# A change to a kernel

A Trainium2 kernel in raw Bass for eight cores. Each change is traced through the code before it is run; then its result is given, and at the end why.

## The inputs

From the reference program:

~~~python
kernel_name = 'mk_seq_postln_d1_jaxref_1024_f4214c'
def setup_inputs(seed: int = 0):
    np.random.seed(seed)
    _w = jnp.asarray
    def _L0_attn_setup():
        import jax, jax.numpy as jnp
        import numpy as np
        INV_SQRT2 = 0.7071067811865476
        def _haar_wavedec(x, level):
            details = []
            a = x
            for _ in range(level):
                e, o = (a[:, :, 0::2, :], a[:, :, 1::2, :])
                details.append((e - o) * INV_SQRT2)
                a = (e + o) * INV_SQRT2
            return [a] + details[::-1]
        def _haar_idwt_step(a, d):
            e = (a + d) * INV_SQRT2
            o = (a - d) * INV_SQRT2
            B, H, Lh, Dh = a.shape
            return jnp.stack([e, o], axis=3).reshape(B, H, 2 * Lh, Dh)
        key = jax.random.key(seed)
        ks = jax.random.split(key, 6)
        B, L, D, H, M = (8, 4096, 1024, 16, 3)
        Dh = D // H
        return {'query': jax.random.normal(ks[0], (B, L, D), jnp.float32), 'W_qkv': jax.random.normal(ks[1], (3 * D, D), jnp.float32) * 0.02, 'b_qkv': jnp.zeros((3 * D,), jnp.float32), 'W_out': jax.random.normal(ks[2], (D, D), jnp.float32) * 0.02, 'b_out': jnp.zeros((D,), jnp.float32), 'weight_q': jax.random.normal(ks[3], (H, M, Dh), jnp.float32), 'weight_v': jax.random.normal(ks[4], (H, M, Dh), jnp.float32)}
    _L0_attn_in = _L0_attn_setup()
    def _L0_ffn_setup():
        import jax, jax.numpy as jnp
        import numpy as np
        DIM = 1024
        HIDDEN = 3072
        SCALE = 1.0 / 127.0
        def _dequant(w_int, dtype):
            return w_int.astype(dtype) * jnp.asarray(SCALE, dtype)
        key = jax.random.key(seed)
        k_x, k_g, k_u, k_d = jax.random.split(key, 4)
        x = jax.random.normal(k_x, (4, 2048, DIM), dtype=jnp.float32)
        w_gate = jax.random.randint(k_g, (HIDDEN, DIM), -127, 128, dtype=jnp.int32)
        w_up = jax.random.randint(k_u, (HIDDEN, DIM), -127, 128, dtype=jnp.int32)
        w_down = jax.random.randint(k_d, (DIM, HIDDEN), -127, 128, dtype=jnp.int32)
        return {'x': x, 'w_gate': w_gate, 'w_up': w_up, 'w_down': w_down}
    _L0_ffn_in = _L0_ffn_setup()
    _d = {
        "L0_attn_query": _L0_attn_in["query"],
        "L0_attn_W_qkv": _L0_attn_in["W_qkv"],
        "L0_attn_b_qkv": _L0_attn_in["b_qkv"],
        "L0_attn_W_out": _L0_attn_in["W_out"],
        "L0_attn_b_out": _L0_attn_in["b_out"],
        "L0_attn_weight_q": _L0_attn_in["weight_q"],
        "L0_attn_weight_v": _L0_attn_in["weight_v"],
        "L0_ffn_w_gate": _L0_ffn_in["w_gate"],
        "L0_ffn_w_up": _L0_ffn_in["w_up"],
        "L0_ffn_w_down": _L0_ffn_in["w_down"],
    }
    _x0 = _d["L0_attn_query"]
    _d["L0_attn_query"] = jax.random.normal(jax.random.fold_in(jax.random.key(seed), 1), (2, 8192, 1024), dtype=_x0.dtype)
    del _x0
    return _d
~~~

## The kernel

This version passes the check below. Parts that the changes do not touch are left out, as marked.

~~~python
import numpy as np
import concourse.bass as bass
import concourse.mybir as mybir
from concourse.bass_utils import run_bass_kernel_spmd
F32 = mybir.dt.float32
BF16 = mybir.dt.bfloat16
I32 = mybir.dt.int32
I8 = mybir.dt.int8
U8 = mybir.dt.uint8
AF = mybir.ActivationFunctionType
ALU = mybir.AluOpType
NCORES = 8
D = 1024
TOK = 2048
NCH = 8
NG = 4
TG = 512
HCN = 24
NQ = 12
S_DEQ = 1.0 / 127.0
S_DEQ2 = S_DEQ * S_DEQ
EPS = 1e-5
NT = 16
NY = 3
NINV = 6
NB = 32
# ... lines 27 to 29 left out
BLOCKS = ([(0, 0), (1, 0), (0, 1), (1, 1)] + [(c, u) for c in range(2, NCH) for u in (0, 1)]
          + [(c, u) for c in range(NCH) for u in (2, 3)])
def _tiles(ap_):
    return ap_.rearrange("p (t i) -> p t i", i=128)
def _wout_bank(t, n):
    return (4 if t <= 6 else (4, 0, 2)[t % 3]) + n
def _down_bank(t, n):
    return (4, 2, 0)[(t % 8) % 3] + n
GU_ORDER = ("M5g", "N2g", "M5u", "N2u", "M1g", "M3g", "Q4g", "M1u", "M7g", "N6g", "M3u", "Q4u", "M7u", "N6u")
GU_A = {"g": 6, "u": 2}
GU_B = {"g": 7, "u": 3}
GU_C = {"g": 4, "u": 0}
GU_D = {"g": 5, "u": 1}
HO = tuple(range(0, 11)) + tuple(range(12, 23)) + (11, 23)
def _gu_done(j, name):
    return 14 * j + GU_ORDER.index(name) + 1
def _build_nc():
    nc = bass.Bass("TRN2", target_bir_lowering=False)
    xn_d = nc.dram_tensor("xn", [TOK, D], F32, kind="ExternalInput").ap()
    wq_d = nc.dram_tensor("wq", [NCH, 128, 8 * 128], F32, kind="ExternalInput").ap()
    wv_d = nc.dram_tensor("wv", [NCH, 128, 8 * 128], F32, kind="ExternalInput").ap()
    wo_d = nc.dram_tensor("wo", [NCH, 128, D], F32, kind="ExternalInput").ap()
    wgu_d = nc.dram_tensor("wgu", [NQ, 128, 8 * 512], I8, kind="ExternalInput").ap()
    wd_d = nc.dram_tensor("wd", [128, HCN * D], I8, kind="ExternalInput").ap()
    wfeat_d = nc.dram_tensor("wfeat", [128, NCH * 6], F32, kind="ExternalInput").ap()
    biasp_d = nc.dram_tensor("biasp", [128, NCH * 2], F32, kind="ExternalInput").ap()
    bout_d = nc.dram_tensor("bout", [1, D], F32, kind="ExternalInput").ap()
    y_d = nc.dram_tensor("y", [TOK, D], F32, kind="ExternalOutput").ap()
    AB = 212800
    _resv = nc.alloc_sbuf_tensor("resv", [128, AB], U8)
    BASE = nc.lookup_mloc(_resv).addr
    def at32(name, off, n):
        return nc.alloc_sbuf_tensor_at(name, [128, n], F32, offset=BASE + off).ap()
    def at16(name, off, n):
        return nc.alloc_sbuf_tensor_at(name, [128, n], BF16, offset=BASE + off).ap()
    cons = at32("t_cons", 0, 16)
    bias = at32("t_bias", 64, 16)
# ... lines 67 to 78 left out
    wd = at16("t_wd", o_h + 49152, HCN * D)
# ... lines 80 to 84 left out
    x1n = at16("t_x1n", o_x1n, NT * D)
    xh = at16("t_xh", o_x1n, 2 * NCH * 1024).rearrange("p (s k t) -> p s k t", k=NCH, t=1024)
    o_w = o_x1n + 32768
    wslot = [at16("t_w0", o_w, 7168), at16("t_w1", o_w + 14336, 7168)]
    slab = at16("t_slab", o_w, 16 * 1024)
    o_t = o_w + 28672
    tx = [at16(f"t_tx{i}", o_t + 4096 * i, 2048).rearrange("p (k t) -> p k t", t=TG) for i in range(3)]
    qb = at16("t_q", o_t + 4096, 4 * TG)
    pr = at16("t_p", o_t + 8192, 2 * 1024)
    o_s = o_t + 12288
    sg = [at32(f"t_sg{i}", o_s + 2048 * i, TG) for i in range(4)]
    a2 = at16("t_a2", o_s, 256).rearrange("p (t i) -> p t i", i=32)
    a1 = at16("t_a1", o_s + 512, 512).rearrange("p (t i) -> p t i", i=64)
    wo = at16("t_wo", o_s + 4096, NCH * D)
    yb = at32("t_yb", o_s + 8192, NY * D)
    haar = at16("t_haar", o_s + 20480, 128)
    assert o_s + 20480 + 256 <= AB
    def xblk(kb, gi):
        return x1T[:, 4 * kb:4 * kb + 4, TG * gi:TG * (gi + 1)]
    x_form = {"M5": xblk(1, 1), "N2": xblk(0, 0), "M1": tx[0], "M3": tx[1], "Q4": tx[2],
              "M7": xblk(1, 0), "N6": xblk(0, 1)}
    w_at = {"M5": 0, "M3": 1, "Q4": 2, "N6": 3, "M7": 4, "N2": 5, "M1": 6}
    def part(j, i):
        o = D * ((1, 2, 0), (0, 1, 2))[j // NQ][i // 2] + TG * (i % 2)
        return yb[:, o:o + TG]
    def w_form(j, m, u):
        o = 1024 * w_at[m] + 512 * u
        return wslot[j % 2][:, o:o + 512]
    pb = [nc.alloc_psum_tensor(f"pb{i}", [128, 512], F32).ap() for i in range(8)]
    S = nc.alloc_semaphore
# ... lines 115 to 127 left out
    s_mix = S("mix_step")
# ... lines 129 to 131 left out
    s_y1 = S("y1")
    s_bn = S("bn_part")
# ... lines 134 to 142 left out
    s_gu = S("gate_up")
    s_p5 = S("m5_copy")
    s_cp = S("corner_copy")
    s_w = S("w_pre")
    s_z = S("z_copy")
    s_fin = S("gate_up_final")
    s_silu = S("silu")
    s_h = S("hidden")
    s_wd = S("wdload")
    s_dn = S("down")
    s_y2 = S("y2")
    s_yn = S("y_norm")
    s_yst = [S(f"ystore{i}") for i in range(NY)]
    def ybt(t):
        return yb[:, D * (t % NY):D * (t % NY + 1)]
    def xrt(t):
        return xr[:, D * t:D * (t + 1)]
    def xbft(t):
        return xbf[:, D * (t % 4):D * (t % 4 + 1)]
    def slabt(c, si):
        return slab[:, 1024 * (2 * c + si):1024 * (2 * c + si + 1)]
    def q_buf(b):
        return _tiles(qb[:, TG * (b % 4):TG * (b % 4 + 1)])
    def p_buf(c):
        return _tiles(pr[:, 1024 * (c % 2):1024 * (c % 2 + 1)])
    def sync_prog(e):
        def x_load(t):
            e.dma_start(out=xrt(t), in_=xn_d[128 * t:128 * (t + 1), :]).then_inc(s_x[t], 16)
# ... lines 171 to 199 left out
    def pool_prog(e):
        e.memset(cons[:, 0:1], EPS).then_inc(s_memset, 1)
        e.memset(cons[:, 2:3], -0.5).then_inc(s_half, 1)
        def slab_load(c):
            e.dma_start(out=slabt(c, 0), in_=wq_d[c]).then_inc(s_slab[2 * c], 16)
            e.dma_start(out=slabt(c, 1), in_=wv_d[c]).then_inc(s_slab[2 * c + 1], 16)
        def haar_diag(n, cols, pattern, off, sign):
            e.wait_ge(s_haar, n)
            e.affine_select(out=cols, in_=cols, pattern=pattern, compare_op=ALU.not_equal, fill=sign,
                            base=-off, channel_multiplier=1).then_inc(s_haar, 1)
        def wo_load(kk):
            e.dma_start(out=wo[:, D * kk:D * (kk + 1)], in_=wo_d[kk]).then_inc(s_wo[kk], 16)
        def bias_add(t):
            e.wait_ge(s_x[t], 16)
            e.wait_ge(s_cast, t + 1)
            e.dma_start(out=xrt(t), in_=bout_d.to_broadcast([128, D]),
                        accum_op=ALU.add).then_inc(s_xb[t], 16)
        def wgu_load(j):
            w = wslot[j % 2]
            if j < 2:
                e.wait_ge(s_proj, (48, 60)[j])
            else:
                e.wait_ge(s_gu, _gu_done(j - 2, "Q4u"))
            e.dma_start(out=w[:, 0:3072], in_=wgu_d[j % NQ][:, 0:3072]).then_inc(s_wgu[j % 2], 16)
            if j >= 2:
                e.wait_ge(s_gu, _gu_done(j - 2, "N6u"))
            e.dma_start(out=w[:, 3072:4096], in_=wgu_d[j % NQ][:, 3072:4096]).then_inc(s_wgu[j % 2], 16)
        def rstd_pool(L):
            e.wait_ge(s_ag, L + 1)
            e.tensor_scalar(out=rs[:, L % 2:L % 2 + 1], in0=mv[:, 2 * (L % 2) + 1:2 * (L % 2) + 2], scalar1=EPS,
                            scalar2=None, op0=ALU.add).then_inc(s_rs, 1)
            e.wait_ge(s_rs, 2 * L + 1)
            e.tensor_tensor(out=rs[:, L % 2:L % 2 + 1], in0=rs[:, L % 2:L % 2 + 1], in1=cons[:, 2:3],
                            op=ALU.pow).then_inc(s_rs, 1)
        slab_load(0)
        e.memset(haar, 0.0).then_inc(s_haar, 1)
        for k in range(2):
            haar_diag(1 + k, haar[:, 64:128], [[-1, 64]], 64 * k, 1.0 - 2.0 * k)
# ... lines 238 to 255 left out
        rstd_pool(11)
        def wd_load(q):
            e.wait_ge(s_wout, 2 * NT)
            if q < 2:
                e.wait_ge(s_x1, NT)
            e.dma_start(out=wd[:, 6 * D * q:6 * D * (q + 1)],
                        in_=wd_d[:, 6 * D * q:6 * D * (q + 1)]).then_inc(s_wd, 16)
        for j in range(2, 2 * NQ):
            wgu_load(j)
            if j in (4, 6, 8, 10):
                rstd_pool(10 + j // 2)
            if j in (2, 3):
                wd_load(j)
            elif j in (11, 12):
                wd_load(j - 11)
    def tensor_prog(e):
        def haar_mm(t):
            e.wait_ge(s_cast, t + 1)
            for i in range(2):
                k = 2 * t + i
                if k >= 4:
                    e.wait_ge(s_hev, k - 3)
                for kk in range(4):
                    f = 128 * (4 * i + kk)
                    mm = e.matmul(pb[4 + k % 4][:, 128 * kk:128 * (kk + 1)], xbft(t)[:, f:f + 128], haar,
                                  start=True, stop=True, skip_group_check=True)
                mm.then_inc(s_hm, 1)
        def proj(b):
            c, u = BLOCKS[b]
# ... lines 285 to 297 left out
        def wout_mm(t, n, ks):
            for kk in ks:
                mm = e.matmul(pb[_wout_bank(t, n)], mix[:, kk * TOK + 128 * t:kk * TOK + 128 * (t + 1)],
                              wo[:, D * kk + TG * n:D * kk + TG * (n + 1)],
                              start=(kk == 0), stop=(kk == 7), skip_group_check=True)
            return mm
# ... lines 304 to 347 left out
        def product(j, name):
            m, u = name[0:2], name[2]
            if m == "M5":
                bank, opens = GU_A[u], True
            elif m == "N2":
                bank, opens = GU_B[u], True
            elif m == "M3":
                bank, opens = GU_A[u], False
            elif m == "Q4":
                bank, opens = GU_B[u], False
            elif m == "N6":
                bank, opens = GU_D[u], False
            else:
                bank, opens = GU_C[u], False
            w = w_form(j, m, 0 if u == "g" else 1)
            x = x_form[m]
            for kk in range(4):
                mm = e.matmul(pb[bank], w[:, 128 * kk:128 * (kk + 1)], x[:, kk, :],
                              start=(opens and kk == 0), stop=(kk == 3), skip_group_check=True)
            mm.then_inc(s_gu, 1)
        def quad(j):
            hh, q = j // NQ, j % NQ
            if q == 0:
                e.wait_ge(s_x1D, 128 * (hh + 1))
                if hh == 1:
                    e.wait_ge(s_y2, 15)
            else:
                e.wait_ge(s_silu, 4 * j)
            e.wait_ge(s_wf, 3 * j + 2)
            product(j, "M5g")
            product(j, "N2g")
            if q == 0:
                if hh == 0:
                    e.wait_ge(s_y1, 30)
                else:
                    e.wait_ge(s_y2, 15)
            else:
                e.wait_ge(s_cp, 4 * j)
            product(j, "M5u")
            if q == 0 and hh == 1:
                e.wait_ge(s_y2, 16)
            product(j, "N2u")
            e.wait_ge(s_w, 2 * j + 1)
            e.wait_ge(s_wf, 3 * j + 3)
            if q == 0:
                e.wait_ge(s_xt, 5 * hh + 2)
            product(j, "M1g")
            product(j, "M3g")
            if q == 0:
                e.wait_ge(s_xt, 5 * hh + 3)
            product(j, "Q4g")
            e.wait_ge(s_w, 2 * j + 2)
            product(j, "M1u")
            if q == 0:
                e.wait_ge(s_xt, 5 * hh + 4)
            e.wait_ge(s_z, 2 * j + 1)
            product(j, "M7g")
            if q == 0:
                e.wait_ge(s_xt, 5 * hh + 5)
            product(j, "N6g")
            product(j, "M3u")
            product(j, "Q4u")
            e.wait_ge(s_z, 2 * j + 2)
            product(j, "M7u")
            product(j, "N6u")
        for hh in range(2):
            for q in range(NQ):
                quad(NQ * hh + q)
            if hh == 0:
                e.wait_ge(s_wd, 64)
            for tt in range(8):
                t = 8 * hh + tt
                for n in range(2):
                    if tt >= 3:
                        e.wait_ge(s_y2, 2 * (t - 3) + n + 1)
                    elif tt == 0 and n == 0:
                        e.wait_ge(s_silu, 4 * NQ * (hh + 1))
                    for i, hc in enumerate(HO):
                        if tt == 0 and n == 0:
                            if i == 0:
                                e.wait_ge(s_h, 4 * NQ * (hh + 1) - 4)
                            if i == HCN - 2:
                                e.wait_ge(s_h, 4 * NQ * (hh + 1))
                        mm = e.matmul(pb[_down_bank(t, n)],
                                      h[:, hc * 1024 + 128 * tt:hc * 1024 + 128 * (tt + 1)],
                                      wd[:, D * hc + TG * n:D * hc + TG * (n + 1)],
                                      start=(i == 0), stop=(i == HCN - 1))
                    mm.then_inc(s_dn, 1)
    def scalar_prog(e):
        def haar_evict(t):
            for i in range(2):
                k = 2 * t + i
                e.wait_ge(s_hm, k + 1)
                e.activation(out=xh[:, t // 8, 4 * i:4 * i + 4, 128 * (t % 8):128 * (t % 8 + 1)],
                             in_=_tiles(pb[4 + k % 4]), func=AF.Copy, bias=0.0, scale=1.0).then_inc(s_hev, 1)
        def q_evict(b):
            c = BLOCKS[b][0]
# ... lines 445 to 449 left out
            e.activation(out=dst[:, :, 0:16], in_=src[:, :, 0:16], func=AF.Identity,
                         bias=bq8[:, c:c + 1], scale=al3[:, c, 0:1]).then_inc(s_q, 1)
            e.activation(out=dst[:, :, 16:32], in_=src[:, :, 16:32], func=AF.Copy,
                         bias=0.0, scale=al3[:, c, 1:2]).then_inc(s_q, 1)
# ... lines 454 to 457 left out
        def rstd(L):
            e.wait_ge(s_ag, L + 1)
            e.activation(out=rs[:, L % 2:L % 2 + 1], in_=mv[:, 2 * (L % 2) + 1:2 * (L % 2) + 2], func=AF.Ln,
                         bias=cons[:, 0:1], scale=1.0).then_inc(s_rs, 1)
            e.wait_ge(s_rs, 2 * L + 1)
            e.activation(out=rs[:, L % 2:L % 2 + 1], in_=rs[:, L % 2:L % 2 + 1], func=AF.Exp,
                         bias=0.0, scale=-0.5).then_inc(s_rs, 1)
# ... lines 465 to 486 left out
        def m5_copy(j, i):
            e.wait_ge(s_gu, _gu_done(j, "M5" + "gu"[i]))
            if j == 0:
                e.wait_ge(s_wout, 2 * NT)
            elif j == NQ:
                e.wait_ge(s_yst[0], 32)
            else:
                e.wait_ge(s_w, 2 * j - 1 + i)
            e.activation(out=part(j, i), in_=pb[GU_A["gu"[i]]], func=AF.Copy, bias=0.0, scale=1.0).then_inc(s_p5, 1)
        def corner_copy(j, i):
            u = "gu"[i // 2]
            e.wait_ge(s_gu, _gu_done(j, ("M3", "Q4")[i % 2] + u))
            if j == 0:
                e.wait_ge(s_wout, 2 * NT)
            elif j == NQ:
                e.wait_ge(s_yst[1 + i // 2], 48)
            else:
                e.wait_ge(s_fin, 4 * j - 3 + (1, 0, 3, 2)[i])
                if i >= 2:
                    e.wait_ge(s_h, 4 * j - 5 + i)
            e.activation(out=part(j, 2 + i), in_=pb[(GU_A, GU_B)[i % 2][u]], func=AF.Copy,
                         bias=0.0, scale=1.0).then_inc(s_cp, 1)
        def z_copy(j, i):
            u = "gu"[i]
            e.wait_ge(s_gu, _gu_done(j, "M1" + u))
            if i == 1 and j > 0:
                e.wait_ge(s_h, 4 * j)
            if j == 0:
                e.wait_ge(s_y1, 32 - 4 * i)
            elif j == NQ:
                e.wait_ge(s_y2, 16)
            e.activation(out=pb[GU_D[u]], in_=pb[GU_C[u]], func=AF.Copy, bias=0.0, scale=-1.0).then_inc(s_z, 1)
        def silu(j, i, bank):
            if j > 0:
                e.wait_ge(s_h, 4 * (j - 1) + i + 1)
            e.activation(out=sg[i], in_=pb[bank], func=AF.Silu, bias=0.0, scale=S_DEQ).then_inc(s_silu, 1)
        for hh in range(2):
            for q in range(NQ):
                j = NQ * hh + q
                m5_copy(j, 0)
# ... lines 527 to 538 left out
                e.wait_ge(s_fin, 4 * j + 2)
                silu(j, 3, GU_D["g"])
                corner_copy(j, 3)
            for tt in range(8):
                if NT + 8 * hh + tt != NT + 7:
                    rstd(NT + 8 * hh + tt)
    def vector_prog(e):
        def cast(t):
            e.wait_ge(s_x[t], 16)
            if t >= 4:
                e.wait_ge(s_hm, 2 * (t - 3))
            e.tensor_copy(xbft(t), xrt(t)).then_inc(s_cast, 1)
        def alphas():
            e.wait_ge(s_wfeat, 16)
            for j, cst in ((0, C_L3), (1, C_L3), (2, C_L2)):
                e.scalar_tensor_tensor(out=al3[:, :, j], in0=wf3[:, :, j], scalar=cst,
                                       in1=wf3[:, :, 3 + j], op0=ALU.mult, op1=ALU.mult).then_inc(s_alpha, 1)
            e.wait_ge(s_bias, 16)
            e.tensor_scalar(out=bv8, in0=bias3[:, :, 1], scalar1=8.0, scalar2=None,
                            op0=ALU.mult).then_inc(s_alpha, 1)
            e.wait_ge(s_alpha, 4)
            e.scalar_tensor_tensor(out=bq8, in0=bias3[:, :, 0], scalar=8.0, in1=al3[:, :, 0],
                                   op0=ALU.mult, op1=ALU.mult).then_inc(s_alpha, 1)
        def qv_product(b):
            c, u = BLOCKS[b]
# ... lines 564 to 574 left out
        def inverse(c, half):
            p = p_buf(c)
            n = NINV * (8 * half + c)
            e.wait_ge(s_pv, 2 * (BLOCKS.index((c, 2 * half + 1)) + 1))
            e.tensor_tensor(out=a2[:, :, 0:16], in0=p[:, :, 0:16], in1=p[:, :, 16:32],
                            op=ALU.add).then_inc(s_mix, 1)
            e.tensor_tensor(out=a2[:, :, 16:32], in0=p[:, :, 0:16], in1=p[:, :, 16:32],
                            op=ALU.subtract).then_inc(s_mix, 1)
            e.wait_ge(s_mix, n + 2)
            e.tensor_tensor(out=a1[:, :, 0:32], in0=a2, in1=p[:, :, 32:64], op=ALU.add).then_inc(s_mix, 1)
            e.tensor_tensor(out=a1[:, :, 32:64], in0=a2, in1=p[:, :, 32:64], op=ALU.subtract).then_inc(s_mix, 1)
            m = _tiles(mix[:, c * TOK + 1024 * half:c * TOK + 1024 * (half + 1)])
            e.wait_ge(s_mix, n + 4)
            e.tensor_tensor(out=m[:, :, 0:64], in0=a1, in1=p[:, :, 64:128], op=ALU.add).then_inc(s_mix, 1)
            e.tensor_tensor(out=m[:, :, 64:128], in0=a1, in1=p[:, :, 64:128], op=ALU.subtract).then_inc(s_mix, 1)
        def yt(L):
            return xrt(L) if L < NT else ybt(L)
        def bn_half(L, n, done):
            st = bst[:, 12 * (L % 2):12 * (L % 2 + 1)]
            e.wait_ge(done, 2 * (L % NT) + n + 1)
            e.bn_stats(out=st[:, 6 * n:6 * (n + 1)], in_=yt(L)[:, TG * n:TG * (n + 1)]).then_inc(s_bn, 1)
        def bn_join(L):
            e.wait_ge(s_bn, 2 * L + 2)
            e.bn_aggr(out=mv[:, 2 * (L % 2):2 * (L % 2 + 1)], in_=bst[:, 12 * (L % 2):12 * (L % 2 + 1)]).then_inc(s_ag, 1)
        def stats(L, done):
            for n in range(2):
                bn_half(L, n, done)
            bn_join(L)
        def normalise(L, dst, lo, hi, done):
            if lo == 0:
                e.wait_ge(s_rs, 2 * L + 2)
            e.tensor_scalar(out=dst, in0=yt(L)[:, lo:hi], scalar1=mv[:, 2 * (L % 2):2 * (L % 2) + 1],
                            scalar2=rs[:, L % 2:L % 2 + 1], op0=ALU.subtract, op1=ALU.mult).then_inc(done, 1)
        def x1_norm(t):
            normalise(t, x1n[:, D * t:D * (t + 1)], 0, D, s_x1)
        def y_norm(t):
            normalise(NT + t, ybt(NT + t), 0, D, s_yn)
        def w_sum(j, i):
            w = wslot[j % 2].rearrange("p (s f) -> p s f", f=1024)
            if i == 0:
                e.wait_ge(s_wgu[j % 2], 32 * (j // 2 + 1))
                if j >= 2:
                    e.wait_ge(s_gu, _gu_done(j - 2, "N6u"))
                e.tensor_tensor(out=w[:, 4:6], in0=w[:, 0:4:3], in1=w[:, 2:3].to_broadcast([128, 2, 1024]),
                                op=ALU.add).then_inc(s_wf, 1)
            elif i == 1:
                e.wait_ge(s_wf, 3 * j + 1)
                e.tensor_tensor(out=w[:, 0:4:3], in0=w[:, 0:4:3], in1=w[:, 1:2].to_broadcast([128, 2, 1024]),
                                op=ALU.add).then_inc(s_wf, 1)
            else:
                e.tensor_tensor(out=w[:, 6], in0=w[:, 1], in1=w[:, 2], op=ALU.subtract).then_inc(s_wf, 1)
        def x_sum(hh, i):
            e.wait_ge(s_x1D, 128 * (hh + 1))
            if i >= 3:
                e.wait_ge(s_xt, 5 * hh + i)
            out, a, b = ((tx[0], xblk(0, 0), xblk(1, 1)), (tx[1], xblk(0, 1), xblk(1, 1)),
                         (tx[2], xblk(1, 0), xblk(0, 0)), (xblk(1, 0), xblk(1, 0), xblk(1, 1)),
                         (xblk(0, 1), xblk(0, 0), xblk(0, 1)))[i]
            e.tensor_tensor(out=out, in0=a, in1=b, op=ALU.subtract if i in (1, 2) else ALU.add).then_inc(s_xt, 1)
        def w_pre(j, i):
            u = "gu"[i]
            e.wait_ge(s_gu, _gu_done(j, "N2" + u))
            e.wait_ge(s_p5, 2 * j + 1 + i)
            if i == 0 and j > 0:
                e.wait_ge(s_silu, 4 * j)
            elif i == 1 and j > 0:
                e.wait_ge(s_h, 4 * j - 1)
            if j == 0:
                e.wait_ge(s_y1, 2 * NT)
            e.tensor_tensor(out=pb[GU_C[u]], in0=pb[GU_B[u]], in1=part(j, i), op=ALU.subtract).then_inc(s_w, 1)
        def final(j, i):
            u = "gu"[i // 2]
            e.wait_ge(s_gu, _gu_done(j, ("M7", "N6")[i % 2] + u))
            e.wait_ge(s_cp, 4 * j + 2 * (i // 2) + 2)
            bank = pb[(GU_C, GU_D)[i % 2][u]]
            e.tensor_tensor(out=bank, in0=bank, in1=part(j, 2 + 2 * (i // 2) + 1 - i % 2),
                            op=ALU.subtract).then_inc(s_fin, 1)
        def h_mult(j, i):
            hc = j % NQ + (0, NQ, 0, NQ)[i]
            gi = (1, 0, 0, 1)[i]
            e.wait_ge(s_silu, 4 * j + i + 1)
            if i < 2:
                e.wait_ge(s_cp, 4 * j + 3 + i)
                up = part(j, 4 + i)
            else:
                e.wait_ge(s_fin, 4 * j + i + 1)
                up = pb[(GU_C, GU_D)[i - 2]["u"]]
            e.tensor_tensor(out=h[:, hc * 1024 + gi * TG:hc * 1024 + (gi + 1) * TG],
                            in0=up, in1=sg[i], op=ALU.mult).then_inc(s_h, 1)
        def y1_add(t):
            e.wait_ge(s_xb[t], 16)
            for n in range(2):
                e.wait_ge(s_wout, 2 * t + n + 1)
                e.tensor_tensor(out=xrt(t)[:, TG * n:TG * (n + 1)], in0=pb[_wout_bank(t, n)],
                                in1=xrt(t)[:, TG * n:TG * (n + 1)], op=ALU.add).then_inc(s_y1, 1)
# ... lines 670 to 714 left out
        for hh in range(2):
            for q in range(NQ):
# ... lines 717 to 723 left out
                if q < NQ - 1:
                    for i in range(3):
                        w_sum(j + 1, i)
                if 1 <= j < 10 and j % 2:
                    x1_norm(11 + j // 2)
                elif 1 <= j < 10:
                    stats(11 + j // 2, s_y1)
                final(j, 0)
                final(j, 1)
                if q == 0 and hh == 1:
                    e.wait_ge(s_dn, 16)
                h_mult(j, 0)
                h_mult(j, 1)
                final(j, 2)
                final(j, 3)
                h_mult(j, 2)
            h_mult(NQ * hh + NQ - 1, 3)
            for tt in range(8):
                t = 8 * hh + tt
                if t >= NY:
                    e.wait_ge(s_yst[(NT + t) % NY], 16 * (t // NY))
                for n in range(2):
                    e.wait_ge(s_dn, 2 * t + n + 1)
                    e.scalar_tensor_tensor(out=ybt(NT + t)[:, TG * n:TG * (n + 1)], in0=pb[_down_bank(t, n)],
                                           scalar=S_DEQ2, in1=x1n[:, D * t + TG * n:D * t + TG * (n + 1)],
                                           op0=ALU.mult, op1=ALU.add).then_inc(s_y2, 1)
                    bn_half(NT + t, n, s_y2)
                bn_join(NT + t)
                if t == 7:
                    continue
                if t < NT - 1:
                    y_norm(t)
                else:
                    normalise(NT + t, ybt(NT + t)[:, 0:TG], 0, TG, s_yn)
                    normalise(NT + t, ybt(NT + t)[:, TG:D], TG, D, s_yn)
                if 1 <= t < 4:
                    w_sum(NQ, t - 1)
                if t == 4:
                    x_sum(1, 0)
                elif t in (5, 6):
                    x_sum(1, 2 * t - 9)
                    x_sum(1, 2 * t - 8)
    with nc.Block() as block:
        block.sync(sync_prog)
        block.scalar(scalar_prog)
# ... lines 769 to 772 left out
def _pack_lhsT(w_t, n_out_chunks):
    d_in, d_out = w_t.shape
    k = d_in // 128
    a = w_t.reshape(k, 128, n_out_chunks, 128)
    return np.ascontiguousarray(a.transpose(2, 1, 0, 3)).reshape(n_out_chunks, 128, k * 128)
# ... lines 778 to 789 left out
    wo = np.ascontiguousarray(w_out.T).reshape(NCH, 128, D)
    def _to_i8(a):
        assert a.dtype == np.int32 and a.dtype.byteorder in ("=", "<")
        return np.ascontiguousarray(a.view(np.int8)[..., 0::4])
# ... lines 794 to 799 left out
    wd = _to_i8(np.ascontiguousarray(
        w_down.T.reshape(HCN, 128, D).transpose(1, 0, 2)).reshape(128, HCN * D))
    def _per_partition(a):
        return np.ascontiguousarray(a.reshape(NCH, 128, -1).transpose(1, 0, 2)).reshape(128, -1)
# ... lines 804 to 809 left out
def kernel(**inputs):
    x = np.asarray(inputs["L0_attn_query"], dtype=np.float32)
    common = _host_pack(inputs)
    _BREV = [0, 4, 2, 6, 1, 5, 3, 7]
# ... lines 814 to 821 left out
~~~

## The check

Each version is built for the chip and then run in the instruction-level simulator with its race detector on. The run must end, and the outputs must be finite and agree with the reference within bounds. A version can fail by a data race, a semaphore race, a deadlock, NaN or inf, wrong values, a read of memory that it has not written, or a refusal by the build. The simulator fills memory that was never written with NaN and refuses most reads of bytes that still belong to an earlier tile. The race detector takes semaphore waits and drains, with what follows from them, as order. Queue order serves between TensorE's matmuls and transposes, except in the row-tile case below; on another engine it does not order a compute instruction's write after an earlier compute instruction's read, whatever the distance. It also counts as data races, when nothing orders them, two engines on one PSUM bank and 32-partition quadrant, reads included; two matmuls from different row tiles of one tiling mode into one bank and quadrant; and two Pool instructions in which different Q7 cores both read or both write the same 16 partitions, the cores being counted from each operand's start partition. A wait on an engine's compute instruction covers its earlier compute instructions. Most reads of SBUF or PSUM bytes last written under another tensor's name are refused, padding included.

## Change 1, to the kernel above

~~~diff
--- before.py
+++ after.py
@@ -33,14 +33,13 @@
     return ap_.rearrange("p (t i) -> p t i", i=128)
 def _wout_bank(t, n):
     return (4 if t <= 6 else (4, 0, 2)[t % 3]) + n
-def _down_bank(t, n):
-    return (4, 2, 0)[(t % 8) % 3] + n
 GU_ORDER = ("M5g", "N2g", "M5u", "N2u", "M1g", "M3g", "Q4g", "M1u", "M7g", "N6g", "M3u", "Q4u", "M7u", "N6u")
 GU_A = {"g": 6, "u": 2}
 GU_B = {"g": 7, "u": 3}
 GU_C = {"g": 4, "u": 0}
 GU_D = {"g": 5, "u": 1}
-HO = tuple(range(0, 11)) + tuple(range(12, 23)) + (11, 23)
+NK = HCN // 2
+DN_BANKS = ((6, 7, 4, 5), (2, 3, 0, 1))
 def _gu_done(j, name):
     return 14 * j + GU_ORDER.index(name) + 1
 def _build_nc():
@@ -87,22 +86,42 @@
     o_w = o_x1n + 32768
     wslot = [at16("t_w0", o_w, 7168), at16("t_w1", o_w + 14336, 7168)]
     slab = at16("t_slab", o_w, 16 * 1024)
-    o_t = o_w + 28672
-    tx = [at16(f"t_tx{i}", o_t + 4096 * i, 2048).rearrange("p (k t) -> p k t", t=TG) for i in range(3)]
-    qb = at16("t_q", o_t + 4096, 4 * TG)
-    pr = at16("t_p", o_t + 8192, 2 * 1024)
-    o_s = o_t + 12288
+    tf = at16("t_tf", o_w, 3 * NK * TG).rearrange("p (s c f) -> p s c f", c=NK, f=TG)
+    o_s = o_w + 28672
     sg = [at32(f"t_sg{i}", o_s + 2048 * i, TG) for i in range(4)]
     a2 = at16("t_a2", o_s, 256).rearrange("p (t i) -> p t i", i=32)
     a1 = at16("t_a1", o_s + 512, 512).rearrange("p (t i) -> p t i", i=64)
     wo = at16("t_wo", o_s + 4096, NCH * D)
     yb = at32("t_yb", o_s + 8192, NY * D)
-    haar = at16("t_haar", o_s + 20480, 128)
-    assert o_s + 20480 + 256 <= AB
+    o_t = o_s + 20480
+    tx = [at16(f"t_tx{i}", o_t + 4096 * i, 2048).rearrange("p (k t) -> p k t", t=TG) for i in range(3)]
+    hs = at16("t_hs", o_t, 4 * NK * 128).rearrange("p (s c t) -> p s c t", c=NK, t=128)
+    qb = at16("t_q", o_t + 4096, 4 * TG)
+    pr = at16("t_p", o_t + 8192, 2 * 1024)
+    haar = at16("t_haar", o_t + 12288, 128)
+    assert o_t + 12288 + 256 <= AB
+    h3 = h.rearrange("p (c t) -> p c t", t=1024)
+    wd3 = wd.rearrange("p (c d) -> p c d", d=D)
+    def h_block(pair, r, k):
+        o = 256 * (pair % 4) + 128 * r
+        return h3[:, NK * k:NK * (k + 1), o:o + 128]
+    def h_slot(pair, name):
+        order = {"s1": 0, "s7": 1, "s6": 2, "free": 3}
+        for _ in range(pair % 4):
+            order = {"s7": order["free"], "s6": order["s1"], "s1": order["s7"], "free": order["s6"]}
+        return hs[:, order[name]]
+    def w_block(k, n):
+        return wd3[:, NK * k:NK * (k + 1), TG * n:TG * (n + 1)]
     def xblk(kb, gi):
         return x1T[:, 4 * kb:4 * kb + 4, TG * gi:TG * (gi + 1)]
-    x_form = {"M5": xblk(1, 1), "N2": xblk(0, 0), "M1": tx[0], "M3": tx[1], "Q4": tx[2],
-              "M7": xblk(1, 0), "N6": xblk(0, 1)}
+    def x_temp(hh, i):
+        if hh == 0:
+            return tx[i]
+        return x1n[:, 2048 * i:2048 * (i + 1)].rearrange("p (k t) -> p k t", t=TG)
+    def x_form(hh, m):
+        if m in ("M1", "M3", "Q4"):
+            return x_temp(hh, ("M1", "M3", "Q4").index(m))
+        return {"M5": xblk(1, 1), "N2": xblk(0, 0), "M7": xblk(1, 0), "N6": xblk(0, 1)}[m]
     w_at = {"M5": 0, "M3": 1, "Q4": 2, "N6": 3, "M7": 4, "N2": 5, "M1": 6}
     def part(j, i):
         o = D * ((1, 2, 0), (0, 1, 2))[j // NQ][i // 2] + TG * (i % 2)
@@ -149,7 +168,15 @@
     s_silu = S("silu")
     s_h = S("hidden")
     s_wd = S("wdload")
+    s_wp = S("wd_in_place")
+    s_tf = S("wd_sum")
+    s_hp = S("h_sum")
     s_dn = S("down")
+    s_p3 = S("m3_copy")
+    s_dw = S("down_pre")
+    s_pc = S("down_corner_copy")
+    s_zd = S("down_z_copy")
+    s_df = S("down_final")
     s_y2 = S("y2")
     s_yn = S("y_norm")
     s_yst = [S(f"ystore{i}") for i in range(NY)]
@@ -218,6 +245,8 @@
             w = wslot[j % 2]
             if j < 2:
                 e.wait_ge(s_proj, (48, 60)[j])
+            elif j in (NQ, NQ + 1):
+                e.wait_ge(s_dn, 7 * 3 + (4, 6)[j - NQ])
             else:
                 e.wait_ge(s_gu, _gu_done(j - 2, "Q4u"))
             e.dma_start(out=w[:, 0:3072], in_=wgu_d[j % NQ][:, 0:3072]).then_inc(s_wgu[j % 2], 16)
@@ -262,12 +291,12 @@
                         in_=wd_d[:, 6 * D * q:6 * D * (q + 1)]).then_inc(s_wd, 16)
         for j in range(2, 2 * NQ):
             wgu_load(j)
-            if j in (4, 6, 8, 10):
-                rstd_pool(10 + j // 2)
+            if j in (3, 4, 5, 6):
+                rstd_pool(9 + j)
             if j in (2, 3):
                 wd_load(j)
-            elif j in (11, 12):
-                wd_load(j - 11)
+            elif j in (7, 8):
+                wd_load(j - 7)
     def tensor_prog(e):
         def haar_mm(t):
             e.wait_ge(s_cast, t + 1)
@@ -360,17 +389,64 @@
             else:
                 bank, opens = GU_C[u], False
             w = w_form(j, m, 0 if u == "g" else 1)
-            x = x_form[m]
+            x = x_form(j // NQ, m)
             for kk in range(4):
                 mm = e.matmul(pb[bank], w[:, 128 * kk:128 * (kk + 1)], x[:, kk, :],
                               start=(opens and kk == 0), stop=(kk == 3), skip_group_check=True)
             mm.then_inc(s_gu, 1)
+        def down_product(bank, left, right, opens):
+            for c in range(NK):
+                yield c
+                mm = e.matmul(pb[bank], left[:, c], right[:, c], start=(opens and c == 0), stop=(c == NK - 1),
+                              skip_group_check=True)
+            mm.then_inc(s_dn, 1)
+        def down_pair(pair):
+            hh, first, second = pair // 4, pair % 4 == 0, pair % 4 == 1
+            a, b, cc, d = DN_BANKS[pair % 2]
+            done = 4 * NQ * (hh + 1)
+            if first:
+                e.wait_ge(s_silu, done)
+                e.wait_ge(s_wp, 6)
+                e.wait_ge(s_h, done - 4)
+            elif second:
+                e.wait_ge(s_cp, done)
+                e.wait_ge(s_h, done)
+            else:
+                e.wait_ge(s_y2, 4 * (pair - 2) + 1)
+                e.wait_ge(s_pc, 2 * (pair - 2) + 1)
+            for c in down_product(a, h_block(pair, 0, 0), w_block(0, 1), True):
+                if first and c == NK - 1:
+                    e.wait_ge(s_h, done - 1)
+            if not first and not second:
+                e.wait_ge(s_y2, 4 * (pair - 2) + 2)
+                e.wait_ge(s_pc, 2 * (pair - 2) + 2)
+            for c in down_product(b, h_block(pair, 1, 1), w_block(1, 0), True):
+                pass
+            e.wait_ge(s_hp, 5 * pair + 2)
+            e.wait_ge(s_p3, pair + 1)
+            for c in down_product(a, h_block(pair, 0, 1), w_block(1, 1), False):
+                pass
+            e.wait_ge(s_hp, 5 * pair + 5)
+            e.wait_ge(s_dw, pair + 1)
+            e.wait_ge(s_tf, 9 * hh + 3)
+            for c in down_product(cc, h_slot(pair, "s1"), tf[:, 0], False):
+                pass
+            for c in down_product(b, h_block(pair, 1, 0), w_block(0, 0), False):
+                pass
+            e.wait_ge(s_zd, pair + 1)
+            for c in down_product(cc, h_slot(pair, "s7"), tf[:, 1], False):
+                if first and c % 4 == 0:
+                    e.wait_ge(s_tf, 9 * hh + 4 + c // 4)
+            for c in down_product(d, h_slot(pair, "s6"), tf[:, 2], False):
+                if first and c % 4 == 0:
+                    e.wait_ge(s_tf, 9 * hh + 7 + c // 4)
         def quad(j):
             hh, q = j // NQ, j % NQ
             if q == 0:
                 e.wait_ge(s_x1D, 128 * (hh + 1))
                 if hh == 1:
-                    e.wait_ge(s_y2, 15)
+                    e.wait_ge(s_y2, 12)
+                    e.wait_ge(s_pc, 6)
             else:
                 e.wait_ge(s_silu, 4 * j)
             e.wait_ge(s_wf, 3 * j + 2)
@@ -380,12 +456,14 @@
                 if hh == 0:
                     e.wait_ge(s_y1, 30)
                 else:
-                    e.wait_ge(s_y2, 15)
+                    e.wait_ge(s_y2, 13)
+                    e.wait_ge(s_pc, 7)
             else:
                 e.wait_ge(s_cp, 4 * j)
             product(j, "M5u")
             if q == 0 and hh == 1:
-                e.wait_ge(s_y2, 16)
+                e.wait_ge(s_y2, 14)
+                e.wait_ge(s_pc, 8)
             product(j, "N2u")
             e.wait_ge(s_w, 2 * j + 1)
             e.wait_ge(s_wf, 3 * j + 3)
@@ -413,26 +491,8 @@
         for hh in range(2):
             for q in range(NQ):
                 quad(NQ * hh + q)
-            if hh == 0:
-                e.wait_ge(s_wd, 64)
-            for tt in range(8):
-                t = 8 * hh + tt
-                for n in range(2):
-                    if tt >= 3:
-                        e.wait_ge(s_y2, 2 * (t - 3) + n + 1)
-                    elif tt == 0 and n == 0:
-                        e.wait_ge(s_silu, 4 * NQ * (hh + 1))
-                    for i, hc in enumerate(HO):
-                        if tt == 0 and n == 0:
-                            if i == 0:
-                                e.wait_ge(s_h, 4 * NQ * (hh + 1) - 4)
-                            if i == HCN - 2:
-                                e.wait_ge(s_h, 4 * NQ * (hh + 1))
-                        mm = e.matmul(pb[_down_bank(t, n)],
-                                      h[:, hc * 1024 + 128 * tt:hc * 1024 + 128 * (tt + 1)],
-                                      wd[:, D * hc + TG * n:D * hc + TG * (n + 1)],
-                                      start=(i == 0), stop=(i == HCN - 1))
-                    mm.then_inc(s_dn, 1)
+            for pair in range(4 * hh, 4 * hh + 4):
+                down_pair(pair)
     def scalar_prog(e):
         def haar_evict(t):
             for i in range(2):
@@ -514,12 +574,40 @@
             if j == 0:
                 e.wait_ge(s_y1, 32 - 4 * i)
             elif j == NQ:
-                e.wait_ge(s_y2, 16)
+                e.wait_ge(s_y2, 12 + 4 * i)
             e.activation(out=pb[GU_D[u]], in_=pb[GU_C[u]], func=AF.Copy, bias=0.0, scale=-1.0).then_inc(s_z, 1)
         def silu(j, i, bank):
             if j > 0:
                 e.wait_ge(s_h, 4 * (j - 1) + i + 1)
+            if j == NQ:
+                e.wait_ge(s_dn, 7 * 4)
             e.activation(out=sg[i], in_=pb[bank], func=AF.Silu, bias=0.0, scale=S_DEQ).then_inc(s_silu, 1)
+        def m3_copy(pair):
+            t = 2 * pair
+            e.wait_ge(s_dn, 7 * pair + 1)
+            if pair % 4 == 0:
+                e.wait_ge(s_h, 4 * NQ * (pair // 4 + 1))
+            if t >= NY:
+                e.wait_ge(s_yst[(NT + t) % NY], 16 * (t // NY))
+            e.activation(out=ybt(NT + t)[:, 0:TG], in_=pb[DN_BANKS[pair % 2][0]], func=AF.Copy,
+                         bias=0.0, scale=1.0).then_inc(s_p3, 1)
+        def down_corner(pair, i):
+            t = 2 * pair + i
+            e.wait_ge(s_dn, 7 * pair + (3, 5)[i])
+            if i == 0:
+                e.wait_ge(s_dw, pair + 1)
+            elif t >= NY:
+                e.wait_ge(s_yst[(NT + t) % NY], 16 * (t // NY))
+            e.activation(out=ybt(NT + t)[:, TG * i:TG * (i + 1)], in_=pb[DN_BANKS[pair % 2][i]], func=AF.Copy,
+                         bias=0.0, scale=1.0).then_inc(s_pc, 1)
+        def down_z(pair):
+            cc, d = DN_BANKS[pair % 2][2:4]
+            e.wait_ge(s_dn, 7 * pair + 4)
+            if pair % 4 == 1:
+                e.wait_ge(s_h, 4 * NQ * (pair // 4 + 1))
+            elif pair % 4 >= 2:
+                e.wait_ge(s_y2, 4 * (pair - 2) + 4)
+            e.activation(out=pb[d], in_=pb[cc], func=AF.Copy, bias=0.0, scale=1.0).then_inc(s_zd, 1)
         for hh in range(2):
             for q in range(NQ):
                 j = NQ * hh + q
@@ -539,9 +627,14 @@
                 e.wait_ge(s_fin, 4 * j + 2)
                 silu(j, 3, GU_D["g"])
                 corner_copy(j, 3)
-            for tt in range(8):
-                if NT + 8 * hh + tt != NT + 7:
-                    rstd(NT + 8 * hh + tt)
+            for pair in range(4 * hh, 4 * hh + 4):
+                m3_copy(pair)
+                down_corner(pair, 0)
+                down_z(pair)
+                down_corner(pair, 1)
+                rstd(NT + 2 * pair)
+                if pair != 3:
+                    rstd(NT + 2 * pair + 1)
     def vector_prog(e):
         def cast(t):
             e.wait_ge(s_x[t], 16)
@@ -589,16 +682,16 @@
             e.tensor_tensor(out=m[:, :, 64:128], in0=a1, in1=p[:, :, 64:128], op=ALU.subtract).then_inc(s_mix, 1)
         def yt(L):
             return xrt(L) if L < NT else ybt(L)
-        def bn_half(L, n, done):
+        def bn_half(L, n, done, count):
             st = bst[:, 12 * (L % 2):12 * (L % 2 + 1)]
-            e.wait_ge(done, 2 * (L % NT) + n + 1)
+            e.wait_ge(done, count)
             e.bn_stats(out=st[:, 6 * n:6 * (n + 1)], in_=yt(L)[:, TG * n:TG * (n + 1)]).then_inc(s_bn, 1)
         def bn_join(L):
-            e.wait_ge(s_bn, 2 * L + 2)
+            e.wait_ge(s_bn, 2 * L + (3 if L >= NT and L % 2 == 0 else 2))
             e.bn_aggr(out=mv[:, 2 * (L % 2):2 * (L % 2 + 1)], in_=bst[:, 12 * (L % 2):12 * (L % 2 + 1)]).then_inc(s_ag, 1)
         def stats(L, done):
             for n in range(2):
-                bn_half(L, n, done)
+                bn_half(L, n, done, 2 * L + n + 1)
             bn_join(L)
         def normalise(L, dst, lo, hi, done):
             if lo == 0:
@@ -613,6 +706,8 @@
             w = wslot[j % 2].rearrange("p (s f) -> p s f", f=1024)
             if i == 0:
                 e.wait_ge(s_wgu[j % 2], 32 * (j // 2 + 1))
+                if j in (NQ, NQ + 1):
+                    e.wait_ge(s_dn, 7 * 3 + (4, 7)[j - NQ])
                 if j >= 2:
                     e.wait_ge(s_gu, _gu_done(j - 2, "N6u"))
                 e.tensor_tensor(out=w[:, 4:6], in0=w[:, 0:4:3], in1=w[:, 2:3].to_broadcast([128, 2, 1024]),
@@ -622,13 +717,82 @@
                 e.tensor_tensor(out=w[:, 0:4:3], in0=w[:, 0:4:3], in1=w[:, 1:2].to_broadcast([128, 2, 1024]),
                                 op=ALU.add).then_inc(s_wf, 1)
             else:
+                if j == NQ:
+                    e.wait_ge(s_dn, 7 * 3 + 6)
                 e.tensor_tensor(out=w[:, 6], in0=w[:, 1], in1=w[:, 2], op=ALU.subtract).then_inc(s_wf, 1)
+        def wd_in_place(i):
+            c = slice(4 * (i % 3), 4 * (i % 3) + 4)
+            e.wait_ge(s_wd, 64)
+            out, b = ((w_block(0, 1), w_block(1, 1)), (w_block(1, 0), w_block(0, 0)))[i // 3]
+            e.tensor_tensor(out=out[:, c], in0=out[:, c], in1=b[:, c], op=ALU.subtract).then_inc(s_wp, 1)
+        def wd_sum(hh, s, i):
+            c = slice(4 * i, 4 * i + 4)
+            if s == 0:
+                e.wait_ge(s_wd, 64)
+                e.wait_ge(s_gu, _gu_done(NQ * (hh + 1) - 2, "N6u"))
+                a, b = w_block(0, 0), w_block(1, 1)
+            else:
+                e.wait_ge(s_gu, _gu_done(NQ * (hh + 1) - 1, "N6u"))
+                e.wait_ge(s_h, 4 * NQ * (hh + 1))
+                e.wait_ge(s_wp, 6)
+                e.wait_ge(s_tf, 9 * hh + i + 1)
+                a, b = (w_block(1, 0), w_block(0, 1))[s - 1], tf[:, 0]
+            e.tensor_tensor(out=tf[:, s, c], in0=a[:, c], in1=b[:, c], op=ALU.add).then_inc(s_tf, 1)
+        def h_sum(pair, i):
+            hh = pair // 4
+            n = 5 * pair
+            if pair % 4 == 0:
+                e.wait_ge(s_gu, _gu_done(NQ * (hh + 1) - 1, "N6u"))
+                e.wait_ge(s_h, 4 * NQ * (hh + 1) - 1)
+                if pair > 0:
+                    e.wait_ge(s_dn, 7 * pair)
+            else:
+                e.wait_ge(s_h, 4 * NQ * (hh + 1))
+                e.wait_ge(s_dn, 7 * (pair - 1) + (0, 0, 4, 4, 6)[i])
+            if i in (1, 3):
+                e.wait_ge(s_hp, n + i)
+            blocks = {(r, k): h_block(pair, r, k) for r in range(2) for k in range(2)}
+            out, a, b = ((h_slot(pair, "s7"), blocks[0, 1], blocks[1, 1]), (blocks[0, 1], blocks[0, 1], blocks[0, 0]),
+                         (h_slot(pair, "s6"), blocks[1, 0], blocks[0, 0]), (blocks[1, 0], blocks[1, 0], blocks[1, 1]),
+                         (h_slot(pair, "s1"), blocks[0, 0], blocks[1, 1]))[i]
+            e.tensor_tensor(out=out, in0=a, in1=b, op=ALU.subtract if i in (0, 2) else ALU.add).then_inc(s_hp, 1)
+        def down_pre(pair):
+            a, b, cc, d = DN_BANKS[pair % 2]
+            e.wait_ge(s_dn, 7 * pair + 2)
+            e.wait_ge(s_p3, pair + 1)
+            if pair % 4 == 0:
+                e.wait_ge(s_silu, 4 * NQ * (pair // 4 + 1))
+            elif pair % 4 == 1:
+                e.wait_ge(s_z, 2 * NQ * (pair // 4 + 1))
+            else:
+                e.wait_ge(s_zd, pair - 1)
+            e.tensor_tensor(out=pb[cc], in0=pb[b], in1=ybt(NT + 2 * pair)[:, 0:TG], op=ALU.add).then_inc(s_dw, 1)
+        def down_final(pair, i):
+            bank = pb[DN_BANKS[pair % 2][2 + i]]
+            e.wait_ge(s_dn, 7 * pair + 6 + i)
+            e.wait_ge(s_pc, 2 * pair + 1 + i)
+            e.tensor_tensor(out=bank, in0=bank, in1=ybt(NT + 2 * pair + i)[:, TG * i:TG * (i + 1)],
+                            op=ALU.subtract).then_inc(s_df, 1)
+        def down_out(pair, i):
+            t, n = ((2 * pair, 1), (2 * pair + 1, 0), (2 * pair, 0), (2 * pair + 1, 1))[i]
+            if i < 2:
+                e.wait_ge(s_dn, 7 * pair + (3, 5)[i])
+                if t >= NY:
+                    e.wait_ge(s_yst[(NT + t) % NY], 16 * (t // NY))
+            else:
+                e.wait_ge(s_df, 2 * pair + i - 1)
+            e.scalar_tensor_tensor(out=ybt(NT + t)[:, TG * n:TG * (n + 1)], in0=pb[DN_BANKS[pair % 2][i]],
+                                   scalar=S_DEQ2, in1=x1n[:, D * t + TG * n:D * t + TG * (n + 1)],
+                                   op0=ALU.mult, op1=ALU.add).then_inc(s_y2, 1)
+            bn_half(NT + t, n, s_y2, 4 * pair + i + 1)
         def x_sum(hh, i):
             e.wait_ge(s_x1D, 128 * (hh + 1))
+            if hh == 1 and i < 3:
+                e.wait_ge(s_y2, 12)
             if i >= 3:
                 e.wait_ge(s_xt, 5 * hh + i)
-            out, a, b = ((tx[0], xblk(0, 0), xblk(1, 1)), (tx[1], xblk(0, 1), xblk(1, 1)),
-                         (tx[2], xblk(1, 0), xblk(0, 0)), (xblk(1, 0), xblk(1, 0), xblk(1, 1)),
+            out, a, b = ((x_temp(hh, 0), xblk(0, 0), xblk(1, 1)), (x_temp(hh, 1), xblk(0, 1), xblk(1, 1)),
+                         (x_temp(hh, 2), xblk(1, 0), xblk(0, 0)), (xblk(1, 0), xblk(1, 0), xblk(1, 1)),
                          (xblk(0, 1), xblk(0, 0), xblk(0, 1)))[i]
             e.tensor_tensor(out=out, in0=a, in1=b, op=ALU.subtract if i in (1, 2) else ALU.add).then_inc(s_xt, 1)
         def w_pre(j, i):
@@ -641,6 +805,8 @@
                 e.wait_ge(s_h, 4 * j - 1)
             if j == 0:
                 e.wait_ge(s_y1, 2 * NT)
+            elif j == NQ:
+                e.wait_ge(s_zd, 3 + i)
             e.tensor_tensor(out=pb[GU_C[u]], in0=pb[GU_B[u]], in1=part(j, i), op=ALU.subtract).then_inc(s_w, 1)
         def final(j, i):
             u = "gu"[i // 2]
@@ -724,45 +890,81 @@
                 if q < NQ - 1:
                     for i in range(3):
                         w_sum(j + 1, i)
-                if 1 <= j < 10 and j % 2:
-                    x1_norm(11 + j // 2)
-                elif 1 <= j < 10:
-                    stats(11 + j // 2, s_y1)
+                else:
+                    for i in range(3):
+                        wd_sum(hh, 0, i)
+                if 1 <= j <= 5:
+                    x1_norm(10 + j)
+                    if j < 5:
+                        stats(11 + j, s_y1)
+                elif j in (7, 8):
+                    for i in range(2):
+                        wd_in_place(2 * (j - 7) + i)
+                elif j in (9, 10):
+                    wd_in_place(j - 5)
                 final(j, 0)
                 final(j, 1)
                 if q == 0 and hh == 1:
-                    e.wait_ge(s_dn, 16)
+                    e.wait_ge(s_dn, 7 * 4)
                 h_mult(j, 0)
                 h_mult(j, 1)
                 final(j, 2)
-                final(j, 3)
-                h_mult(j, 2)
-            h_mult(NQ * hh + NQ - 1, 3)
-            for tt in range(8):
-                t = 8 * hh + tt
-                if t >= NY:
-                    e.wait_ge(s_yst[(NT + t) % NY], 16 * (t // NY))
-                for n in range(2):
-                    e.wait_ge(s_dn, 2 * t + n + 1)
-                    e.scalar_tensor_tensor(out=ybt(NT + t)[:, TG * n:TG * (n + 1)], in0=pb[_down_bank(t, n)],
-                                           scalar=S_DEQ2, in1=x1n[:, D * t + TG * n:D * t + TG * (n + 1)],
-                                           op0=ALU.mult, op1=ALU.add).then_inc(s_y2, 1)
-                    bn_half(NT + t, n, s_y2)
-                bn_join(NT + t)
-                if t == 7:
-                    continue
-                if t < NT - 1:
-                    y_norm(t)
+                if q < NQ - 1:
+                    final(j, 3)
+                    h_mult(j, 2)
+            pair = 4 * hh
+            h_mult(j, 2)
+            h_sum(pair, 0)
+            h_sum(pair, 1)
+            final(j, 3)
+            h_mult(j, 3)
+            for i in range(2, 5):
+                h_sum(pair, i)
+            for pair in range(4 * hh, 4 * hh + 4):
+                more = pair % 4 < 3
+                down_pre(pair)
+                if pair % 4 == 0:
+                    for i in range(3):
+                        wd_sum(hh, 1, i)
+                elif more:
+                    h_sum(pair + 1, 0)
+                    h_sum(pair + 1, 1)
+                elif hh == 0:
+                    x_sum(1, 0)
+                    x_sum(1, 1)
+                down_out(pair, 0)
+                if pair % 4 == 0:
+                    for i in range(3):
+                        wd_sum(hh, 2, i)
+                    h_sum(pair + 1, 0)
+                    h_sum(pair + 1, 1)
+                if more:
+                    h_sum(pair + 1, 2)
+                    h_sum(pair + 1, 3)
+                elif hh == 0:
+                    for i in range(2, 5):
+                        x_sum(1, i)
+                down_out(pair, 1)
+                down_final(pair, 0)
+                down_out(pair, 2)
+                bn_join(NT + 2 * pair)
+                if more:
+                    h_sum(pair + 1, 4)
+                elif hh == 0:
+                    w_sum(NQ, 0)
+                    w_sum(NQ, 1)
+                y_norm(2 * pair)
+                down_final(pair, 1)
+                down_out(pair, 3)
+                bn_join(NT + 2 * pair + 1)
+                if pair == 3:
+                    w_sum(NQ, 2)
+                elif pair < 7:
+                    y_norm(2 * pair + 1)
                 else:
+                    t = 2 * pair + 1
                     normalise(NT + t, ybt(NT + t)[:, 0:TG], 0, TG, s_yn)
                     normalise(NT + t, ybt(NT + t)[:, TG:D], TG, D, s_yn)
-                if 1 <= t < 4:
-                    w_sum(NQ, t - 1)
-                if t == 4:
-                    x_sum(1, 0)
-                elif t in (5, 6):
-                    x_sum(1, 2 * t - 9)
-                    x_sum(1, 2 * t - 8)
     with nc.Block() as block:
         block.sync(sync_prog)
         block.scalar(scalar_prog)
~~~

### Trace

1. The diff in order.
 - `_down_bank` and `HO` go; `NK`=12 and `DN_BANKS` = (6,7,4,5),(2,3,0,1) come.
 - SBUF: `tf` lies over `wslot` and `sg`; `tx`, `qb`, `pr` and `haar` move up; `hs` lies over `tx`; hh=1 takes its x temps from `x1n`.
 - Semaphores `s_wp`, `s_tf`, `s_hp`, `s_p3`, `s_dw`, `s_pc`, `s_zd` and `s_df` are added; `s_dn` now counts 7 per pair.
 - Pool: `wgu_load` 12/13 wait on `s_dn`; `rstd_pool` and `wd_load` move earlier.
 - PE: `down_product` and `down_pair` replace the direct down matmuls; `quad(12)` waits change.
 - ACT: `m3_copy`, `down_corner`, `down_z`, rstd per pair.
 - DVE: `bn_half` counts, `wd_in_place`, `wd_sum`, `h_sum`, `down_pre`, `down_final`, `down_out`, a new schedule.

2. Algebra. Is it a right Strassen form? Bank a gets M3=A00(B01-B11), then M5=(A01+A00)B11, which gives C01. Bank b gets M4=A11(B10-B00), then M2=(A10+A11)B00, which gives C10. `down_pre` seeds cc with M4+M3, then M1 is added; `down_z` copies that to d; cc gains M7 and d gains M6. `down_final` subtracts C01 from cc, leaving M1+M4+M7-M5=C00, and C10 from d, leaving M1+M3-M2+M6=C11. `tf[:,1]`=(B10-B00)+(B00+B11)=B10+B11 and `tf[:,2]`=B01+B00. The formulas are right.

3. Seeds with `opens` False: do cc and d accumulate? The Trainium skill's PSUM page says engine writes leave the written bits alone and that a matmul adds where they are set. Banks 4, 5, 0 and 1 carry set bits from their use in the quads, and no pair opens them. They accumulate.

4. SBUF. `tf` has 3*12*512*2=36864 bytes: 28672 of `wslot` plus 8192 of `sg`. Slice 0 (bytes 0 to 12288, in slot 0) waits for quad 10's N6u. Slices 1 and 2 wait for quad 11's N6u and `s_h` 48, so the last sg read is over. On return, `wgu_load(12)` writes bytes 0 to 8192 after `s_dn` 25 (M1 of pair 3); `w_sum(12,2)` writes 12288 to 14336 after 27; load 13 writes 14336 to 22528 after 27, and its sums follow 28; `silu(12)` waits 28. Each matches the last read of its slice. `hs` is 12288 bytes, exactly the three `tx`, and its first writer waits for quad 11. The total end is unchanged.

5. Pool and DVE schedule. `wd_in_place(0)` at j=7 waits `s_wd` 64. Could that hang? The fourth load, `wd_load(1)`, follows `wgu_load(8)`, which needs quad 6's N6u; DVE's preceding `w_sum(8,0)` already needs that load. `wd_load(0)` needs `s_x1` 16, met by `x1_norm(15)` at j=5. `rstd_pool(12)` stands after `wgu_load(3)`, needing quad 1, while DVE at j=2 has just passed `w_sum(3)`. No cycle appears.

6. Statistics counts. Before a pair, `s_bn` is 2L with L=16+2*pair. Three halves precede `bn_join` of the even tile, so 2L+3 is right; the odd tile needs 2(L+1)+2=2L+4, also right. The slot `bst[0]` is rewritten in the next pair after `y_norm` waited `s_rs`, itself after `s_ag`.

7. yb slots. `m3_copy(4)` has t=8, slot 0, and waits 32: stores of t=2 and 5. `down_corner(4,1)` has t=9, slot 1, waiting 48: t=0, 3, 6. For pair 0, `m3_copy` waits `s_h` 48, so the parts of quad 11 are dead. `down_corner(pair,0)` overwrites the M3 copy only after `s_dw`. These hold. The store program in sync_prog is left out.

8. h. Pair 0 tokens are gi=0, h_mult i=1 and 2, so `s_h` 47 suffices for `h_sum(0,0)`; PE's chunk 11 of A00 waits 47 before its matmul. In-place A01 and A10 writes each wait for their preceding sum. Good.

9. Now PSUM readers by bank. After product 3 (M5), bank a is complete and two engines want it. ACT, in `down_corner(pair,0)`: `e.wait_ge(s_dn, 7 * pair + (3, 5)[i])`, then `e.wait_ge(s_dw, pair + 1)`, then reads `pb[DN_BANKS[pair % 2][0]]`. DVE, in `down_out(pair,0)`: `e.wait_ge(s_dn, 7 * pair + (3, 5)[i])`, then reads `in0=pb[DN_BANKS[pair % 2][i]]` with i=0, the same bank. For pair 0 that is bank 6 on all 128 partitions, both after `s_dn` 3.

10. Does anything order those two reads? DVE's program between `down_pre(0)` and `down_out(0,0)` holds three `wd_sum(0,1,i)`, whose waits are `s_gu`, `s_h`, `s_wp` and `s_tf`: none comes from ACT's corner copy. t=0 is below NY, so no `s_yst` wait is taken. In the other direction ACT waits `s_dw` 1, from `down_pre`, which precedes `down_out`; it never waits for `s_y2`. The first DVE wait on `s_pc` is in `down_final(pair,0)`, after both `down_out` 0 and 1. So the reads are unordered.

11. Could a later pair or PE link them? For pair 1, DVE passes `h_sum(2,0)` and `h_sum(2,1)` (waits `s_h`, `s_dn` 7, `s_hp`) and then `down_out(1,0)`, t=2, again without `s_pc`. Bank b repeats the shape: `down_corner(pair,1)` and `down_out(pair,1)` both start from `s_dn` 7*pair+5, with, where `pair % 4 < 3`, `h_sum(pair+1,2)` and `h_sum(pair+1,3)` before the DVE one, waiting only on `s_h`, `s_dn` and `s_hp`. PE's `down_pair` for pair+2 waits both `s_y2` and `s_pc`, which guards the next write against both readers but not the readers against each other.

12. Do two reads matter? The check counts two engines on one bank and quadrant as a data race, reads included, and the Trainium skill's PSUM page says a ScalarE read with a VectorE read raises a collision. The quads avoid this shape: `h_mult` for i<2 reads `part(j, 4 + i)`, the SBUF copy, instead of the bank ACT copies.

13. Remaining: bank cc is read by `down_z` after `s_dn` 4 and next written by M7 after `s_zd`; bank b is read by `down_pre` after 2 and written by M2 after `s_dw`. These close.

14. Weighing: values, counts, slots and progress hold on the printed lines. The unordered ACT and DVE reads of banks 6 and 7 in pair 0, repeated in every pair, stand on every schedule. The forecast is a PSUM bank conflict reported as a data race.

Verdict before the run: it fails with a data race (chance of passing: 7 in 100).

### Result

The version failed with a data race.

~~~text
RaceCondition: Single-core race (core 0)
WRITE(t_a2_68) without proper synchronization with prior op WRITE(t_slab_62) that updates slab14 to 16, but this WRITE only waited on slab14 >= 0. The prior op is SDMA packets on SWDGE queue 0 (qPoolDynamic) engines 0,1,2,3,4,5,6,7,8,9,10,11,12,13,14,15 (#14 on engine 0).
Prior Instruction I-7041 :  PL DMACopy out=[dt.bfloat16@t_slab_62_set+14336:[[16384, 128], [1, 1024]]] in=[dt.float32@wq_set+917504:[[1024, 128], [1, 1024]]] queue=qPoolDynamic mode=Copy oob_is_err=True cce_op=AluOpType.bypass single_packet=False ant_dge_precooked=False  update:S[slab14]+=16
Current Instruction I-4971 : DVE TensorTensor out=[dt.bfloat16@t_a2_68_set:[[256, 128], [32, 8], [1, 16]]] in=[dt.bfloat16@t_p_77_set:[[2048, 128], [128, 8], [1, 16]], dt.bfloat16@t_p_77_set+16:[[2048, 128], [128, 8], [1, 16]]] op=AluOpType.add  update:S[mix_step]++1
~~~

## Trying a fix

The message pairs the Pool load of `t_slab` at byte offset 14336 elements, which raises slab14, with the DVE write of `t_a2` in `inverse`. 14336 bf16 elements are 28672 bytes, so slab 14 starts at `o_w + 28672`. The slab is 32768 bytes long. Before the change that address was `o_t`, and `tx[0]`, written much later, took the overhang. Now `o_s = o_w + 28672`, so `a2` (512 bytes) and `a1` (1024 bytes), both used during the projections, lie on slab 14, and DVE waits for no slab load. A wait would not help, because the weights would still be overwritten. The two need other bytes: the 4096 of `tx[0]` at the new `o_t`, below `qb`, are free then. The fault of trace steps 9 to 12, both reads of banks 6 and 7 and their counterparts, is separate and hidden behind this one; `down_out` has to wait on `s_pc`.

~~~diff
--- before.py
+++ after.py
@@ -90,9 +90,9 @@
     o_s = o_w + 28672
     sg = [at32(f"t_sg{i}", o_s + 2048 * i, TG) for i in range(4)]
-    a2 = at16("t_a2", o_s, 256).rearrange("p (t i) -> p t i", i=32)
-    a1 = at16("t_a1", o_s + 512, 512).rearrange("p (t i) -> p t i", i=64)
     wo = at16("t_wo", o_s + 4096, NCH * D)
     yb = at32("t_yb", o_s + 8192, NY * D)
     o_t = o_s + 20480
+    a2 = at16("t_a2", o_t, 256).rearrange("p (t i) -> p t i", i=32)
+    a1 = at16("t_a1", o_t + 512, 512).rearrange("p (t i) -> p t i", i=64)
     tx = [at16(f"t_tx{i}", o_t + 4096 * i, 2048).rearrange("p (k t) -> p k t", t=TG) for i in range(3)]
     hs = at16("t_hs", o_t, 4 * NK * 128).rearrange("p (s c t) -> p s c t", c=NK, t=128)
@@ -778,4 +778,5 @@
             if i < 2:
                 e.wait_ge(s_dn, 7 * pair + (3, 5)[i])
+                e.wait_ge(s_pc, 2 * pair + 1 + i)
                 if t >= NY:
                     e.wait_ge(s_yst[(NT + t) % NY], 16 * (t // NY))
~~~

`a2` and `a1` end at `o_t + 1536`, below `qb`, and `x_sum(0, 0)` overwrites them only after `s_x1D`, likely ordered behind the last `s_x1`. The total is unchanged. The new wait puts each DVE bank read after ACT's copy. Its risk is a deadlock, but `down_corner` and `down_z` need only `s_dw`, earlier `s_y2` counts and products whose sums DVE has already issued. A third fault in the large change or in left-out lines remains possible. Chance of passing: 77 in 100.

The patched version passed the check.

The run confirms that both edits together pass; it was not run on a chip, and neither hunk was tested alone. They cure the overlap and order the two bank reads, giving up the overlap of those reads.

"byte offset 14336 elements" is an element offset. "DVE waits for no slab load" is too wide: the message names slab14. "need only `s_dw`" leaves out `s_yst` and `s_h`. The `s_x1D` order was guessed from left-out lines, and "behind the last `s_x1`" is false: `x1_norm(15)` stands at j=5, while quad 0 already needs all five sums of `x_sum(0, i)`, so these can follow only earlier counts of `s_x1`.

## Why change 1 failed

The deciding rule, two writes to the same bytes that nothing orders, comes from the message; the overlap comes from the code. In the passing kernel `o_s` was o_w+40960, past the slab's end.

A chip would be harmed (not run). A load that lands late destroys `a2`. One that lands early leaves chunk 7's Wq overwritten before its projection. By the message nothing orders the two.

The trace in hindsight. The right outcome came from a wrong cause: the trace blamed the ACT and DVE reads of banks 6 and 7 and never compared `a2` with `slab`. Step 1 is false in "`tx`, `qb`, `pr` and `haar` move up": `haar` stays at o_w+61440. That step also leaves out that `a2`, `a1`, `sg`, `wo` and `yb` move down 12288 bytes, which decides the case. Step 14 is false in "values, counts, slots and progress hold on the printed lines": `a2` and `a1` overwrite 1536 bytes per partition of the Wq slab of chunk 7.

Steps 9 to 12 hold by the code in that the two reads are unordered, but the message does not report that pair, and no run had it without the overlap. Two side remarks in them are too wide. In step 10, "it never waits for `s_y2`" is true of `down_corner` but not of ACT as a whole: `down_z` waits for counts of earlier pairs when `pair % 4 >= 2`. In step 11, the waits of `down_pair` on `s_y2` and `s_pc` are taken only in the last two pairs of each half. Neither orders the two reads of one pair. The patched version no longer leaves them unordered, since `down_out` waits `s_pc` for `2 * pair + 1 + i`. Step 7 leaves the store program unseen.

To carry over. When a change moves the base of a hand-placed SBUF layout, recompute the byte range of every buffer on that base, those from earlier phases included. Compare each with every buffer that shares its bytes while both are in use. An overlay that outgrows its neighbour is easily missed, here a 32768-byte `slab` over 28672 bytes of `wslot`.
